# A change to a kernel

A Trainium2 kernel in raw Bass. Each change is traced through the code before it is run; then its result is given, and at the end why.

## The kernel

This version passes the check below. Parts that the changes do not touch are left out, as marked.

~~~python
from contextlib import ExitStack
import numpy as np
import concourse.bass as bass
from concourse import mybir
F32 = mybir.dt.float32
F32R = mybir.dt.float32r
F16 = mybir.dt.float16
BF16 = mybir.dt.bfloat16
I32 = mybir.dt.int32
ALU = mybir.AluOpType
ACT = mybir.ActivationFunctionType
AX = mybir.AxisListType
P = 128
HEAD = 32
HG = P // HEAD
CHUNK = 512
EPS = 1e-5
FILL = -1e9
def after(eng, semaphore, count):
    if not isinstance(count, int) or count > 0:
        eng.wait_ge(semaphore, count)
def build(nc, x, ctx, mask, g_xattn, g_ffn, w_q, w_kv, w_proj, b_proj, g_x, b_x, g_kv, b_kv,
          ln_gamma, ln_beta, fc1_q, fc1_scales, fc1_bias, fc2_q, fc2_scales, fc2_bias, out):
    B, S, D = x.shape
    KEYS = ctx.shape[1]
    F = fc1_q.shape[1]
    KB = D // P
    FB = F // P
    TT = CHUNK // P
    NCHUNK = B * S // CHUNK
    SCALE = HEAD ** -0.5
    assert B == 2 and KEYS == P and KB == HG and FB % 4 == 0 and NCHUNK % 2 == 0
# ... lines 33 to 35 left out
    x1_dram = nc.dram_tensor("x1_dram", (B, S, D), F32, kind="Internal").ap()
# ... lines 37 to 40 left out
    def sems(scope, *names):
        return [scope.enter_context(nc.semaphore(n)) for n in names]
    with ExitStack() as whole:
        def sb(name, shape, dt, scope=whole):
            return scope.enter_context(nc.sbuf_tensor(name, shape, dt))
        ident = sb("ident", [P, P], F32)
        cols = sb("cols", [P, 6 * KB + FB], F32)
        gx_c, bx_c, gkv_c, bkv_c, lng_c, lnb_c = (cols[:, KB * n:KB * n + KB] for n in range(6))
        b1_c = cols[:, 6 * KB:6 * KB + FB]
        gates = sb("gates", [P, 2], F32)
        half_gate = sb("half_gate", [P, 1], F32)
        expo = sb("expo", [P, 2, TT], F32)
        eps = sb("eps", [P, TT], F32)
        pause = sb("pause", [P, 1], F32)
        pool_pause, act_pause = sb("pool_pause", [P, 1], F32), sb("act_pause", [P, 1], F32)
        b2_rows = sb("b2_rows", [P, D], F32)
        x_in, x_norm = sb("x_in", [P, TT, D], F32), sb("x_norm", [P, TT, D], F32)
        xt_f = [sb(f"xt_f{n}", [P, CHUNK], F32) for n in range(2)]
        xt_hi = [sb(f"xt_hi{n}", [P, KB, CHUNK], F32R) for n in range(2)]
        xt_lo = [sb(f"xt_lo{n}", [P, KB, CHUNK], F32R) for n in range(2)]
# ... lines 61 to 66 stand in the diff
        x1_stored = [whole.enter_context(nc.semaphore(f"x1_stored{n}")) for n in range(2)]
        with ExitStack() as raw:
            s1_raw, q1_raw, s2_raw, q2_raw = (
# ... lines 70 to 75 stand in the diff
            eng.dma_start(s1_raw[:, n, :, :], fc1_scales[:, cols].partition_broadcast(P)).then_inc(w1_loaded[n], 16)
        with ExitStack() as attn:
            def ab(name, shape, dt):
                return sb(name, shape, dt, attn)
            wq_hi = ab("wq_hi", [P, KB, D], F32R)
            wp_hi, wp_lo = ab("wp_hi", [P, KB, D], F32R), ab("wp_lo", [P, KB, D], F32R)
            v_parts = [ab(f"v{n}", [P, B, D], BF16) for n in range(3)]
# ... lines 83 to 90 stand in the diff
        feed_forward(nc, locals())
def split_product(nc, out, stationary, moving, blocks=None):
    n = len(stationary)
    for k in blocks or range(n):
# ... lines 95 to 99 left out
def attention(nc, env):
    g = env.get
    eps, pause, pool_pause, x1_stored = g("eps"), g("pause"), g("pool_pause"), g("x1_stored")
    (wq_hi, wq_lo, wp_hi, wp_lo, k_hi, k_lo, v_parts, fill_col, minus_row, ones16, bp_rows, max_row, ident, expo,
     gx_c, bx_c, gkv_c, bkv_c, x_chunks, x_tiles, x1_tiles, ctx, mask, cols, gates, half_gate, b2_rows) = (g(n) for n in (
         "wq_hi", "wq_lo", "wp_hi", "wp_lo", "k_hi", "k_lo", "v_parts", "fill_col", "minus_row", "ones16", "bp_rows",
# ... lines 106 to 111 stand in the diff
    vectors = [g(n) for n in ("g_x", "b_x", "g_kv", "b_kv", "ln_gamma", "ln_beta", "fc1_bias")]
    NV = 6 * KB + FB
    UNITS = NCHUNK * KB
    PER = 2 * KB
# ... lines 116 to 118 left out
    with ExitStack() as scope:
        def sb(name, shape, dt):
            return scope.enter_context(nc.sbuf_tensor(name, shape, dt))
        def sem(name):
            return scope.enter_context(nc.semaphore(name))
# ... lines 124 to 130 stand in the diff
            vec_rows = tmp("vec_rows", [NV, P], F32)
            ctx_sb = tmp("ctx_sb", [P, B, D], F32)
            ctx_t = tmp("ctx_t", [P, KB, B * KEYS], F32)
            mask_rows = tmp("mask_rows", [P, B * KEYS], I32)
            mask_col = tmp("mask_col", [P, B], I32)
            wkv = tmp("wkv", [P, KB, 2 * D], F32)
            wq_raw, wp_raw = tmp("wq_raw", [P, KB, D], F32), tmp("wp_raw", [P, KB, D], F32)
            valid, masked = tmp("valid", [P, B * KEYS], F32), tmp("masked", [P, B * KEYS], F32)
            n_valid, some_valid, divisor, inv_divisor, fill_a, var_eps, ctx_r = (
                tmp(n, [P, B], F32) for n in ("n_valid", "some_valid", "divisor", "inv_divisor", "fill_a",
                                              "c_var_eps", "c_rstd"))
            k_sum, k_mean = tmp("k_sum", [P, KB, B], F32), tmp("k_mean", [P, KB, B], F32)
            v_rest = tmp("v_rest", [P, B, D], F32)
            minus_f = tmp("minus_f", [P, HG, KEYS], F32)
            ctx_bn, ctx_mv = tmp("c_stats", [P, B, 6], F32), tmp("c_mean_var", [P, B, 2], F32)
            k_full = tmp("k_full", [P, KB, B * KEYS], F32)
        p_f = [sb(f"p_f{n}", [P, CHUNK], F32) for n in range(HG)]
        p_hi = [sb(f"p_hi{n}", [P, CHUNK], F16) for n in range(HG)]
        p_lo = [sb(f"p_lo{n}", [P, CHUNK], F16) for n in range(HG)]
        inv_den = sb("inv_den", [P, CHUNK], F32)
        o_f = [sb(f"o_f{n}", [P, CHUNK], F32) for n in range(2)]
        o_hi = [sb(f"o_hi{n}", [P, KB, CHUNK], F32R) for n in range(2)]
        o_lo = [sb(f"o_lo{n}", [P, KB, CHUNK], F32R) for n in range(2)]
        x_res = [sb(f"x_res{n}", [P, D], F32) for n in range(2)]
        x1_out = [sb(f"x1_out{n}", [P, D], F32) for n in range(2)]
        def psum(name):
            return scope.enter_context(nc.psum_tensor(name, [P, 512], F32))
# ... lines 158 to 175 left out
        (stats_some, stats_ready, ln_step, rstd_ready, norm_ready, xt_turned, xt_f_ready, xt_hi_ready, xt_lo_ready,
         q_done, q_f_ready, q_hi_ready, q_lo_ready, max_done, max_taken, max_turned, max_row_ready, s_done,
         p_f_ready, p_hi_ready, p_lo_dve, p_lo_pool, pv_done, den_inv, o_f_ready, o_hi_ready, o_lo_ready,
         proj_done, x1_ready, res_biased) = (sem(n) for n in (
# ... lines 180 to 184 left out
        def real(i, k, n):
            return not isinstance(i, int) or 0 <= PER * i + k < n
# ... lines 187 to 196 left out
        def load_vectors(eng, which):
            for n in which:
                v, at = vectors[n], n * KB
                eng.dma_start(vec_rows[at:at + v.shape[0] // P, :], v.rearrange("(n p) -> n p", p=P)).then_inc(vec_loaded, 16)
# ... lines 201 to 204 left out
        def _(sp):
            def load_x(i, c):
                if real(i, KB * c, UNITS + KB):
# ... lines 208 to 214 left out
                    sp.dma_start(x_in[:, :, :], source).then_inc(x_loaded, 16)
# ... lines 216 to 238 left out
            def load_weights():
                w_kv = g("w_kv").rearrange("(k p) n -> p k n", p=P)
                sp.dma_start(wkv[:, :, 0:D], w_kv[:, :, 0:D]).then_inc(wk_loaded, 16)
                sp.dma_start(wq_raw[:, :, :], g("w_q").rearrange("(k p) n -> p k n", p=P)).then_inc(wq_loaded, 16)
                sp.dma_start(wkv[:, :, D:2 * D], w_kv[:, :, D:2 * D]).then_inc(wv_loaded, 16)
# ... lines 244 to 248 left out
        def _(pe):
# ... lines 250 to 288 left out
            def weighted_values(i, k):
                v, b, m = PER * i + k, (k // KB) % 2, k % KB
                after(pe, p_hi_ready, HG * (v + 1))
                after(pe, p_lo_dve, HG // 2 * (v + 1))
                after(pe, p_lo_pool, HG // 2 * (v + 1))
                after(pe, o_f_ready, v)
                terms = [(v_parts[0], p_hi), (v_parts[1], p_hi), (v_parts[2], p_hi), (v_parts[0], p_lo), (v_parts[1], p_lo)]
                for n, (part, probs) in enumerate(terms):
                    for j in range(HG):
                        h = HG * m + j
                        nc.tensor.matmul(ps_o[HEAD * j:HEAD * (j + 1), :], part[:, b, h * HEAD:(h + 1) * HEAD], probs[j][:, :],
                                         start=(n == 0), stop=(n == len(terms) - 1))
                for n, probs in enumerate((p_hi, p_lo)):
                    for j in range(HG):
                        last = nc.tensor.matmul(ps_den[HEAD * j:HEAD * (j + 1), :], ones16[:, :], probs[j][:, :],
# ... lines 304 to 309 left out
                after(pe, x1_ready, job - AHEAD - 5)
                for t in range(TT):
                    last = nc.tensor.transpose(ps_xp[:, t * P:(t + 1) * P], x_norm[:, t, n * P:(n + 1) * P], ident[:, :])
                last.then_inc(xt_turned, 1)
# ... lines 314 to 322 stand in the diff
                tokens = slice(t * P, (t + 1) * P)
                last = split_product(nc, proj_bank(i, k)[:, :], [(o_hi[c][:, n, tokens], o_lo[c][:, n, tokens]) for n in range(KB)],
                                     [(wp_hi[:, n, :], wp_lo[:, n, :]) for n in range(KB)], blocks)
                if KB - 1 in blocks:
                    last.then_inc(proj_done, 1)
            def step(i, k):
                first, second = range(KB // 2), range(KB // 2, KB)
                if real(i, k + 1, UNITS):
                    scores_for_max(i, k + 1, (0, 1))
                if real(i, k + 2, UNITS):
                    queries(i, k + 2, first)
                if real(i, k + 1, UNITS):
                    scores_for_max(i, k + 1, (2, 3))
                if real(i, k + 2, UNITS):
                    queries(i, k + 2, second)
                if real(i, k + AHEAD, UNITS + KB):
                    turn_x(i, k + AHEAD)
                if real(i, k - 1, UNITS):
                    weighted_values(i, k - 1)
                if real(i, k + 1, UNITS):
                    turn_maxima(i, k + 1)
# ... lines 344 to 349 stand in the diff
                    scores(i, k, 2)
                    scores(i, k, 3)
                if real(i, k - 5, UNITS):
                    project(i, k - 5, second)
            def turn_context():
# ... lines 355 to 358 left out
                for k in range(KB):
                    if k >= 2:
                        pe.wait_ge(ctx_t_ready, k - 1)
                    for b in range(B):
# ... lines 363 to 366 left out
            def keys(m):
                pe.wait_ge(wk_loaded, 16)
                for k in range(KB):
                    last = nc.tensor.matmul(ps_k[m][:, 0:B * KEYS], wkv[:, k, m * P:(m + 1) * P], ctx_t[:, k, :],
# ... lines 371 to 393 left out
            def second_keys():
                pe.wait_ge(k_hi_ready, B)
            def second_keys_lo():
                pe.wait_ge(k_lo_ready, B)
# ... lines 398 to 404 left out
        def _(act):
            def take_queries(i, k):
# ... lines 407 to 409 left out
                nc.scalar.activation(q_hi[k % 4][:, :], ps_qm[:, :], ACT.Identity, scale=SCALE).then_inc(q_hi_ready, 1)
                after(act, q_lo_ready, v - 1)
                nc.scalar.activation(q_f[k % 2][:, :], ps_qm[:, :], ACT.Identity, scale=SCALE).then_inc(q_f_ready, 1)
            def probabilities(i, k, j):
# ... lines 414 to 419 left out
                nc.scalar.activation(p_f[j][:, :], ps_s[j % 2][:, :], ACT.Exp, bias=fill_col[:, b:b + 1]).then_inc(p_f_ready, 1)
                after(act, pv_done, v)
                nc.scalar.activation(p_hi[j][:, :], ps_s[j % 2][:, :], ACT.Exp, bias=fill_col[:, b:b + 1]).then_inc(p_hi_ready, 1)
            def take_x(i, k):
# ... lines 424 to 427 left out
                nc.scalar.activation(xt_hi[k // KB % 2][:, n, :], ps_xp[:, :], ACT.Identity, bias=shift[:, n:n + 1],
                                     scale=gain[:, n:n + 1]).then_inc(xt_hi_ready, 1)
                after(act, xt_lo_ready, job - 1)
                nc.scalar.activation(xt_f[n % 2][:, :], ps_xp[:, :], ACT.Identity, bias=shift[:, n:n + 1],
                                     scale=gain[:, n:n + 1]).then_inc(xt_f_ready, 1)
            def take_maxima(i, k):
                v = PER * i + k
                after(act, max_turned, v + 1)
                after(act, s_done, HG * (v - 1))
                nc.scalar.copy(max_row[k % 2][0:HG, :], ps_qm[0:HG, :]).then_inc(max_row_ready, 1)
            def outputs_hi(i, k):
                v, c, m = PER * i + k, (k // KB) % 2, k % KB
                after(act, o_f_ready, v + 1)
                after(act, proj_done, KB * (2 * i + k // KB - 1))
                nc.scalar.copy(o_hi[c][:, m, :], o_f[k % 2][:, :]).then_inc(o_hi_ready, 1)
            def step(i, k):
# ... lines 444 to 447 left out
                if real(i, k + 1, UNITS):
                    take_maxima(i, k + 1)
                if real(i, k, UNITS):
                    for j in range(HG):
# ... lines 452 to 457 stand in the diff
                act.dma_start(gates[:, 1:2], g("g_ffn").partition_broadcast(P)).then_inc(gate_loaded, 16)
                act.dma_start(mask_rows[:, :], mask.rearrange("b k -> (b k)").partition_broadcast(P)).then_inc(mask_loaded, 16)
                for b in range(B):
                    act.dma_start(mask_col[:, b:b + 1], mask[b, :].rearrange("(k a) -> k a", a=1)).then_inc(mask_loaded, 16)
# ... lines 462 to 464 left out
                nc.scalar.mul(half_gate[:, :], gates[:, 1:2], 0.5).then_inc(tanh_ready, 1)
                act.wait_ge(cols_ready, 1)
                for k in range(KB):
                    act.wait_ge(ctx_turned, k + 1)
                    nc.scalar.activation(ctx_t[:, k, :], ps_ctx[k % 2][:, 0:B * KEYS], ACT.Identity,
                                         bias=bkv_c[:, k:k + 1], scale=gkv_c[:, k:k + 1]).then_inc(ctx_t_ready, 1)
            def query_weights():
                act.wait_ge(wq_loaded, 16)
                nc.scalar.copy(wq_hi[:, :, :], wq_raw[:, :, :]).then_inc(wq_hi_ready, 1)
            def projection_weights():
                act.wait_ge(minus_ready, 1)
                act.wait_ge(wp_loaded, 16)
                nc.scalar.activation(wp_raw[:, :, :], wp_raw[:, :, :], ACT.Identity, scale=gates[:, 0:1]).then_inc(wp_scaled, 1)
                act.wait_ge(wp_scaled, 1)
                nc.scalar.copy(wp_hi[:, :, :], wp_raw[:, :, :]).then_inc(wp_hi_ready, 1)
                act.wait_ge(bias_loaded, 32)
                nc.scalar.activation(bp_rows[:, :], bp_rows[:, :], ACT.Identity, scale=gates[:, 0:1]).then_inc(bias_scaled, 1)
                nc.scalar.activation(b2_rows[:, :], b2_rows[:, :], ACT.Identity, scale=half_gate[:, :])
            def values_first_part():
                for b in range(B):
                    act.wait_ge(v_done, b + 1)
                    nc.scalar.copy(v_parts[0][:, b, :], ps_v[b][:, :]).then_inc(v_first, 1)
            def values_second_part():
                for b in range(B):
                    act.wait_ge(v_rest_ready, b + 1)
                    nc.scalar.copy(v_parts[1][:, b, :], v_rest[:, b, :]).then_inc(v_second, 1)
            def second_keys_hi():
                act.wait_ge(k_hi_ready, 1)
                for j in range(HG):
# ... lines 494 to 499 stand in the diff
        def _(dve):
            def take_max(i, k, tiles):
                v = PER * i + k
                after(dve, max_turned, v - 1)
                for t in tiles:
                    after(dve, max_done, TT * v + t + 1)
                    nc.vector.reduce_max(maxima[k % 2][:, t, :], ps_max[t % 2][:, :].rearrange("p (j n) -> p j n", j=HG),
# ... lines 507 to 512 left out
            def normalise(i, k):
                v = PER * i + k
                after(dve, o_hi_ready, v - 1)
                after(dve, o_lo_ready, v - 1)
                after(dve, den_inv, v + 1)
                nc.vector.tensor_tensor(o_f[k % 2][:, :], ps_o[:, :], inv_den[:, :], ALU.mult).then_inc(o_f_ready, 1)
            def probabilities_lo(i, k, j):
                v = PER * i + k
                if isinstance(i, int) and v == 0 and j == 0:
                    dve.wait_ge(setup_over, 2)
                after(dve, p_f_ready, HG * v + j + 1)
                after(dve, p_hi_ready, HG * v + j + 1)
                nc.vector.tensor_tensor(p_lo[j][:, :], p_f[j][:, :], p_hi[j][:, :], ALU.subtract).then_inc(p_lo_dve, 1)
            def add_residual(i, k):
                tile = PER * i + k
                after(dve, proj_done, tile + 1)
# ... lines 529 to 531 left out
                nc.vector.tensor_tensor(x1_out[k % 2][:, :], proj_bank(i, k)[:, :], x_res[k % 2][:, :], ALU.add).then_inc(x1_ready, 1)
            def row_stats(i, c):
# ... lines 534 to 537 left out
                for t in range(TT):
                    nc.vector.bn_stats(stats[:, t, :], x_in[:, t, :]).then_inc(stats_some, 1)
# ... lines 540 to 545 left out
            def normalise_rows(i, c):
# ... lines 547 to 552 left out
                for t in range(TT):
                    nc.vector.tensor_scalar(x_norm[:, t, :], x_in[:, t, :], mean_var[:, t, 0:1], ln_r[:, t:t + 1],
                                            ALU.subtract, ALU.mult).then_inc(norm_ready, 1)
            def step(i, k):
# ... lines 557 to 565 left out
                    normalise_rows(i, k // KB + 2)
                if real(i, k - 1, UNITS):
                    invert_sums(i, k - 1)
                if real(i, k, UNITS):
                    probabilities_lo(i, k, 0)
# ... lines 571 to 576 stand in the diff
                ins.then_inc(dve_step, 1)
                dve.wait_ge(dve_step, done[0])
            def context_rows():
                nc.vector.memset(k_hi[:, :, :, :, :].bitcast(F32), 0.0)
                dve.wait_ge(ctx_loaded, 16)
                for b in range(B):
                    last = nc.vector.bn_stats(ctx_bn[:, b, :], ctx_sb[:, b, :])
                link(last)
                for b in range(B):
# ... lines 586 to 588 left out
                for b in range(B):
                    last = nc.vector.tensor_scalar(ctx_sb[:, b, :], ctx_sb[:, b, :], ctx_mv[:, b, 0:1], ctx_r[:, b:b + 1],
                                                   ALU.subtract, ALU.mult)
# ... lines 592 to 594 left out
            def masks():
                dve.wait_ge(mask_loaded, 16 * (1 + B))
                nc.vector.tensor_scalar(masked[:, :], mask_rows[:, :], 0.0, None, ALU.is_equal)
                link(nc.vector.tensor_scalar(valid[:, :], mask_rows[:, :], 0.0, None, ALU.not_equal))
                link(nc.vector.reduce_sum(n_valid[:, :], valid[:, :].rearrange("p (b k) -> p b k", b=B), AX.X))
# ... lines 600 to 602 left out
                link(nc.vector.tensor_scalar(fill_a[:, :], mask_col[:, :], 0.0, FILL, ALU.is_equal, ALU.mult))
                nc.vector.tensor_tensor(fill_col[:, :], fill_a[:, :], some_valid[:, :], ALU.mult).then_inc(fill_ready, 1)
            def key_parts():
                dve.wait_ge(wq_hi_ready, 1)
                half = slice(0, KB // 2)
                nc.vector.tensor_tensor(wq_lo[:, half, :], wq_raw[:, half, :], wq_hi[:, half, :].bitcast(F32),
                                        ALU.subtract).then_inc(wq_lo_ready, 1)
# ... lines 610 to 613 left out
            def key_means():
                dve.wait_ge(k_taken, KB)
                link(nc.vector.reduce_sum(k_sum[:, :, :], k_full[:, :, :].rearrange("p m (b k) -> p m b k", b=B), AX.X))
                for b in range(B):
                    last = nc.vector.tensor_scalar(k_mean[:, :, b], k_sum[:, :, b], inv_divisor[:, b:b + 1], None, ALU.mult)
                link(last)
                for m in range(KB):
                    for b in range(B):
                        keys = slice(b * KEYS, (b + 1) * KEYS)
                        last = nc.vector.scalar_tensor_tensor(
                            out=k_full[:, m, keys], in0=masked[:, keys], scalar=k_mean[:, m, b:b + 1],
                            in1=k_full[:, m, keys], op0=ALU.mult, op1=ALU.add)
                link(last)
                for j in range(HG):
                    at = slice(HEAD * j, HEAD * (j + 1))
                    last = nc.vector.tensor_copy(k_hi[at, 0, :, j, :], k_full[at, :, 0:KEYS])
                last.then_inc(k_hi_ready, 1)
            def keys_lo(b):
                dve.wait_ge(k_hi_ready, b + 1)
                dve.wait_ge(k_zeroed, 1)
                for j in range(HG):
                    at = slice(HEAD * j, HEAD * (j + 1))
                    last = nc.vector.tensor_tensor(k_lo[at, b, :, j, :], k_full[at, :, b * KEYS:(b + 1) * KEYS],
                                                   k_hi[at, b, :, j, :].bitcast(F32), ALU.subtract)
                last.then_inc(k_lo_ready, 1)
            def value_parts():
                for b in range(B):
                    dve.wait_ge(v_first, b + 1)
                    nc.vector.tensor_tensor(v_rest[:, b, :], ps_v[b][:, :], v_parts[0][:, b, :], ALU.subtract).then_inc(v_rest_ready, 1)
                for b in range(B):
                    dve.wait_ge(v_second, b + 1)
# ... lines 645 to 650 stand in the diff
        def _(pool):
            def queries_lo(i, k):
                v = PER * i + k
                after(pool, q_f_ready, v + 1)
                after(pool, s_done, HG * (v - 3))
                nc.gpsimd.tensor_tensor(q_lo[k % 4][:, :], q_f[k % 2][:, :], q_hi[k % 4][:, :].bitcast(F32),
                                        ALU.subtract).then_inc(q_lo_ready, 1)
            def bias_residual(i, k):
                tile = PER * i + k
                after(pool, res_loaded[k % 2], 8 * (tile - k % 2) + 16)
                nc.gpsimd.tensor_tensor(x_res[k % 2][:, :], x_res[k % 2][:, :], bp_rows[:, :], ALU.add).then_inc(res_biased, 1)
            def outputs_lo(i, k):
                v, c, m = PER * i + k, (k // KB) % 2, k % KB
                after(pool, o_hi_ready, v + 1)
                after(pool, proj_done, KB * (2 * i + k // KB - 1))
                nc.gpsimd.tensor_tensor(o_lo[c][:, m, :], o_f[k % 2][:, :], o_hi[c][:, m, :].bitcast(F32),
                                        ALU.subtract).then_inc(o_lo_ready, 1)
            def x_lo(i, k):
# ... lines 669 to 671 left out
                nc.gpsimd.tensor_tensor(xt_lo[c % 2][:, n, :], xt_f[n % 2][:, :], xt_hi[c % 2][:, n, :].bitcast(F32),
                                        ALU.subtract).then_inc(xt_lo_ready, 1)
            def probabilities_lo(i, k, j):
                v = PER * i + k
                if isinstance(i, int) and v == 0 and j == 2:
                    pool.wait_ge(setup_over, 2)
                after(pool, p_f_ready, HG * v + j + 1)
                after(pool, p_hi_ready, HG * v + j + 1)
                nc.gpsimd.tensor_tensor(p_lo[j][:, :], p_f[j][:, :], p_hi[j][:, :], ALU.subtract).then_inc(p_lo_pool, 1)
            def row_scales(i, c):
# ... lines 682 to 687 left out
                nc.gpsimd.tensor_tensor(ln_a[:, :], var, eps[:, :], ALU.add).then_inc(ln_step, 1)
# ... lines 689 to 691 left out
                nc.gpsimd.tensor_tensor(ln_b[:, :], var, ln_r1[:, :], ALU.mult).then_inc(ln_step, 1)
                after(pool, ln_step, 6 * chunk + 3)
                nc.gpsimd.tensor_tensor(ln_c[:, :], ln_b[:, :], ln_r1[:, :], ALU.mult).then_inc(ln_step, 1)
                after(pool, ln_step, 6 * chunk + 4)
                nc.gpsimd.tensor_tensor(ln_a[:, :], ln_c[:, :], eps[:, :], ALU.add).then_inc(ln_step, 1)
# ... lines 697 to 699 left out
                nc.gpsimd.tensor_tensor(ln_r[:, :], ln_r1[:, :], ln_r2[:, :], ALU.mult).then_inc(rstd_ready, 1)
# ... lines 701 to 724 left out
            def constants():
# ... lines 726 to 735 left out
                nc.gpsimd.tensor_tensor(ctx_r[:, :], var_eps[:, :], expo[:, 0, 0:B], ALU.pow).then_inc(ctx_rstd, 1)
            def maxima_constants():
# ... lines 738 to 740 left out
                link(nc.gpsimd.affine_select(out=minus_f[:, :, :], in_=minus_f[:, :, :], compare_op=ALU.not_equal,
                                             fill=-1.0, base=0, pattern=[[-1, HG], [0, KEYS]], channel_multiplier=1))
                nc.gpsimd.tensor_copy(minus_row[:, :, :], minus_f[:, :, :]).then_inc(minus_ready, 1)
            def query_weights_lo():
                pool.wait_ge(wq_hi_ready, 1)
                for k in range(KB // 2, KB):
                    last = nc.gpsimd.tensor_tensor(wq_lo[:, k, :], wq_raw[:, k, :], wq_hi[:, k, :].bitcast(F32), ALU.subtract)
                last.then_inc(wq_lo_ready, 1)
            def projection_weights_lo():
                row_scales(0, 1)
                pool.wait_ge(wp_hi_ready, 1)
                for k in range(KB):
                    last = nc.gpsimd.tensor_tensor(wp_lo[:, k, :], wp_raw[:, k, :], wp_hi[:, k, :].bitcast(F32), ALU.subtract)
                last.then_inc(wp_lo_ready, 1)
                nc.gpsimd.memset(pool_pause[:, :], 0.0).then_inc(setup_over, 1)
            def first_outputs():
                pool.wait_ge(bias_scaled, 1)
                pool.wait_ge(k_lo_ready, B)
            every_step(pool, step, {-8: constants, -6: maxima_constants, -4: query_weights_lo, -2: projection_weights_lo,
                              4: first_outputs})
def feed_forward(nc, env):
    g = env.get
    eps, pause, act_pause = g("eps"), g("pause"), g("act_pause")
    (gates, half_gate, expo, b2_rows, ident, lng_c, lnb_c, b1_c, x1_chunks, out_chunks, fc2_q, fc2_scales, s1_raw, q1_raw,
     s2_raw, q2_raw, load_w1, w1_loaded, w2_loaded) = (g(n) for n in (
# ... lines 766 to 771 stand in the diff
    LAG = 2
    PER = 2 * FB
# ... lines 774 to 790 stand in the diff
        ps_h = [psum("ps_h0"), psum("ps_h1")]
        ps_z = [psum(f"ps_z{t}") for t in range(TT)]
# ... lines 793 to 804 stand in the diff
            with eng.Fori(1, LOOPS - 1) as i:
                for k in range(PER):
                    step(i, k)
            for k in range(PER + LAG + 1):
                step(LOOPS - 1, k)
        def real(i, k):
# ... lines 811 to 832 stand in the diff
            def load_w2(n):
                blocks = slice(GROUP * n, GROUP * (n + 1))
                sp.dma_start(q2_raw[:, blocks, :], fc2_q.rearrange("(f p) d -> p f d", p=P)[:, blocks, :])\
                    .then_inc(w2_loaded[n], 16)
# ... lines 837 to 844 stand in the diff
                if f == LOAD and real(i, FB * (c + 1)):
                    chunk = 2 * i + c + 1
                    if isinstance(i, int) and i == 0 and c == 0:
                        for stored in g("x1_stored"):
# ... lines 849 to 852 left out
                    sp.dma_start(x1[(c + 1) % 2][:, :, :], source)\
                        .then_inc(x1_loaded[(c + 1) % 2], 16)
                if f == EVACUATE and real(i, FB * (c - 1)):
# ... lines 856 to 858 left out
                    after(sp, out_ready, TT * (chunk + 1))
                    sp.dma_start(target, x1[(c - 1) % 2][:, :, :]).then_inc(out_stored[(c - 1) % 2], 16)
# ... lines 861 to 864 left out
        def _(pe):
            def hidden(i, k):
                s, c, f = PER * i + k, (k // FB) % 2, k % FB
                if isinstance(i, int) and i == 0 and k < FB:
                    after(pe, w1_ready, k // 2 + 1)
                if f == 0:
                    after(pe, h_hi_ready, KB * (2 * i + k // FB))
                    after(pe, h_lo_ready, KB * (2 * i + k // FB))
                after(pe, y_f_ready, s - 1)
                cols = slice(f % GROUP * P, (f % GROUP + 1) * P)
                split_product(nc, ps_y[f % 2][:, :], [(w1_hi[:, f // GROUP, n, cols], w1_lo[:, f // GROUP, n, cols]) for n in range(KB)],
                              [(ht_hi[c][:, n, :], ht_lo[c][:, n, :]) for n in range(KB)]).then_inc(y_done, 1)
            def sums(i, k):
                s, f = PER * i + k, k % FB
                if isinstance(i, int) and i == 0 and k < FB:
                    after(pe, w2_ready, k // 2 + 1)
                after(pe, y_hi_ready, s + 1)
                after(pe, y_lo_ready, s + 1)
                for t in range(TT):
                    if f == 0:
                        after(pe, out_ready, TT * (2 * i + k // FB - 1) + t + 1)
                    tokens = slice(t * P, (t + 1) * P)
                    hi, lo = y_hi[f % 4][:, tokens], y_lo[f % 4][:, tokens]
                    nc.tensor.matmul(ps_z[t][:, :], hi, w2_hi[:, f, :], start=(f == 0), stop=False)
                    nc.tensor.matmul(ps_z[t][:, :], hi, w2_lo[:, f, :], start=False, stop=False)
                    last = nc.tensor.matmul(ps_z[t][:, :], lo, w2_hi[:, f, :], start=False, stop=(f == FB - 1))
                last.then_inc(z_used, 1)
# ... lines 892 to 903 left out
                if TURN <= k % FB < TURN + KB:
                    turn_h(i, k // FB + 1, k % FB - TURN)
                if real(i, k - LAG):
                    sums(i, k - LAG)
# ... lines 908 to 920 stand in the diff
                    after(act, y_done, s + 1)
# ... lines 922 to 929 stand in the diff
                    after(act, h_turned, job + 1)
                    after(act, h_hi_ready, job - 1)
                    after(act, h_lo_ready, job - 1)
                    nc.scalar.activation(ht_f[n % 2][:, :], ps_h[n % 2][:, :], ACT.Identity, bias=lnb_c[:, n:n + 1],
                                         scale=lng_c[:, n:n + 1]).then_inc(h_f_ready, 1)
            nc.scalar.activation(act_pause[:, :], half_gate[:, :], ACT.Silu)
            every_step(act, step)
        @block.vector
        def _(dve):
            def split_hidden(i, k):
                s, f = PER * i + k, k % FB
                if isinstance(i, int) and s == 0:
                    for stored in g("x1_stored"):
                        dve.wait_ge(stored, 16 * TT * NCHUNK // 2)
                after(dve, y_f_ready, s + 1)
                after(dve, z_used, s - 3)
                nc.vector.tensor_copy(y_hi[f % 4][:, :], y_f[f % 2][:, :]).then_inc(y_hi_ready, 1)
                after(dve, y_hi_ready, s + 1)
                nc.vector.tensor_tensor(y_lo[f % 4][:, :], y_f[f % 2][:, :], y_hi[f % 4][:, :].bitcast(F32),
                                        ALU.subtract).then_inc(y_lo_ready, 1)
            def split_h(i, c, n):
                chunk = 2 * i + c
                after(dve, h_f_ready, KB * (chunk - 1) + n + 1)
                after(dve, y_done, FB * (chunk - 1))
                nc.vector.tensor_copy(ht_hi[c % 2][:, n, :], ht_f[n % 2][:, :]).then_inc(h_hi_ready, 1)
                after(dve, h_hi_ready, KB * (chunk - 1) + n + 1)
                nc.vector.tensor_tensor(ht_lo[c % 2][:, n, :], ht_f[n % 2][:, :], ht_hi[c % 2][:, n, :].bitcast(F32),
                                        ALU.subtract).then_inc(h_lo_ready, 1)
            def take_sums(i, c):
                chunk = 2 * i + c
                after(dve, z_used, FB * (chunk + 1))
                after(dve, base_ready, TT * (chunk + 1))
# ... lines 962 to 987 stand in the diff
                if f == STATS:
                    after(dve, x1_loaded[b], 16 * (i + (c + 1) // 2 + b))
                    after(dve, stats_ready, chunk - 1)
                    for t in range(TT):
                        nc.vector.bn_stats(stats[:, t, :], x1[b][:, t, :]).then_inc(stats_some, 1)
# ... lines 993 to 998 left out
                if f == NORM:
# ... lines 1000 to 1002 left out
                    for t in range(TT):
                        nc.vector.tensor_scalar(x1_norm[:, t, :], x1[b][:, t, :], mean_var[:, t, 0:1], ln_r[:, t:t + 1],
                                                ALU.subtract, ALU.mult).then_inc(norm_ready, 1)
                if TURN <= f < TURN + KB:
                    split_h(i, c + 1, f - TURN)
                if f == BASE:
                    for t in range(TT):
                        after(dve, norm_ready, TT * (chunk - 1) + t + 1)
                        nc.vector.scalar_tensor_tensor(out=x1[b][:, t, :], in0=x1_norm[:, t, :], scalar=u_scale[:, t:t + 1],
                                                       in1=x1[b][:, t, :], op0=ALU.mult, op1=ALU.add).then_inc(sum_ready, 1)
            every_step(dve, step)
        @block.gpsimd
        def _(pool):
            def step(i, k):
# ... lines 1017 to 1020 left out
                if f == SCALES:
# ... lines 1022 to 1026 left out
                    nc.gpsimd.tensor_tensor(ln_a[:, :], var, eps[:, :], ALU.add).then_inc(ln_step, 1)
# ... lines 1028 to 1030 left out
                    nc.gpsimd.tensor_tensor(ln_b[:, :], var, ln_r1[:, :], ALU.mult).then_inc(ln_step, 1)
                    after(pool, ln_step, steps + 3)
                    nc.gpsimd.tensor_tensor(ln_c[:, :], ln_b[:, :], ln_r1[:, :], ALU.mult).then_inc(ln_step, 1)
                    after(pool, ln_step, steps + 4)
                    nc.gpsimd.tensor_tensor(ln_a[:, :], ln_c[:, :], eps[:, :], ALU.add).then_inc(ln_step, 1)
# ... lines 1036 to 1040 left out
                    nc.gpsimd.tensor_tensor(ln_r[:, :], ln_r1[:, :], ln_r2[:, :], ALU.mult).then_inc(scales_ready, 1)
                if f == BASE:
                    for t in range(TT):
                        after(pool, sum_ready, TT * chunk + t + 1)
                        nc.gpsimd.tensor_tensor(x1[b][:, t, :], x1[b][:, t, :], b2_rows[:, :], ALU.add).then_inc(base_ready, 1)
# ... lines 1046 to 1063 left out
~~~

## The check

Each version is built for the chip and then run in the instruction-level simulator with its race detector on. The run must end, and the outputs must be finite and agree with the reference within bounds. A version can fail by a data race, a semaphore race, a deadlock, NaN or inf, wrong values, a read of memory that it has not written, or a refusal by the build. The simulator fills memory that was never written with NaN and refuses most reads of bytes that still belong to an earlier tile.

## Change 1, to the kernel above

~~~diff
--- before.py
+++ after.py
@@ -61,6 +61,9 @@
         stats, mean_var = sb("x_stats", [P, TT, 6], F32), sb("x_mean_var", [P, TT, 2], F32)
         ln_a, ln_r1, ln_b, ln_c, ln_r2, ln_s2, ln_r, u_scale = (
             sb(n, [P, TT], F32) for n in ("ln_a", "ln_r1", "ln_b", "ln_c", "ln_r2", "ln_s2", "ln_r", "u_scale"))
+        fill_col = sb("fill_col", [P, B], F32)
+        ones16 = sb("ones16", [P, HEAD], BF16)
+        maxima = [sb(f"maxima{n}", [P, TT, HG], F32) for n in range(2)]
         GROUP = 4
         w1_loaded, w2_loaded = ([whole.enter_context(nc.semaphore(f"w{w}_loaded{n}")) for n in range(FB // GROUP)]
                                 for w in (1, 2))
@@ -70,6 +73,55 @@
                 raw.enter_context(nc.sbuf_tensor(name, shape, dt)) for name, shape, dt in (
                     ("s1_raw", [P, FB // GROUP, KB, GROUP * P], F32), ("q1_raw", [P, FB // GROUP, KB, GROUP * P], I32),
                     ("s2_raw", [P, FB, D], F32), ("q2_raw", [P, FB, D], I32)))
+        with ExitStack() as later:
+            def fb(name, shape, dt):
+                return sb(name, shape, dt, later)
+            w1_hi, w1_lo = (fb(n, [P, FB // GROUP, KB, GROUP * P], F32R) for n in ("w1_hi", "w1_lo"))
+            w2_hi, w2_lo = fb("w2_hi", [P, FB, D], F32R), fb("w2_lo", [P, FB, D], F32R)
+            x1_1 = fb("x1_1", [P, TT, D], F32)
+            w_f = [fb(f"w_f{n}", [P, 2 * D], F32) for n in range(2)]
+            y_f = [fb(f"y_f{n}", [P, CHUNK], F32) for n in range(2)]
+            y_hi = [fb(f"y_hi{n}", [P, CHUNK], F32R) for n in range(4)]
+            y_lo = [fb(f"y_lo{n}", [P, CHUNK], F32R) for n in range(4)]
+        w_steps = {-2: (0, 0)}
+        for n in range(FB // 2):
+            w_steps[2 * n] = (1, n)
+            if n > 0:
+                w_steps[2 * n - 3] = (0, n)
+        w_order = [w_steps[k] for k in sorted(w_steps)]
+        w_ready, w_hi_ready, w1_ready, w2_ready = (
+            whole.enter_context(nc.semaphore(n)) for n in ("w_ready", "w_hi_ready", "w1_ready", "w2_ready"))
+        def w_parts(w, n):
+            at = w_order.index((w, n))
+            if w == 0:
+                first = 2 * n % GROUP * P
+                parts = [a[:, 2 * n // GROUP, :, first:first + 2 * P] for a in (w1_hi, w1_lo, s1_raw, q1_raw)]
+                full = w_f[at % 2][:, :].rearrange("p (k c) -> p k c", k=KB)
+            else:
+                parts = [a[:, 2 * n:2 * (n + 1), :] for a in (w2_hi, w2_lo, s2_raw, q2_raw)]
+                full = w_f[at % 2][:, :].rearrange("p (f d) -> p f d", f=2)
+            return (*parts, full, at)
+        def weights_hi(act, w, n):
+            hi, lo, scales, integers, full, at = w_parts(w, n)
+            after(act, w_ready, at + 1)
+            if w == 0:
+                nc.scalar.copy(hi, full).then_inc(w_hi_ready, 1)
+            else:
+                nc.scalar.activation(hi, full, ACT.Identity, scale=half_gate[:, :]).then_inc(w_hi_ready, 1)
+        def weights(dve, w, n):
+            hi, lo, scales, integers, full, at = w_parts(w, n)
+            after(dve, (w1_loaded, w2_loaded)[w][2 * n // GROUP], 32)
+            if at >= 2:
+                before, m = w_order[at - 2]
+                after(dve, (w1_ready, w2_ready)[before], m + 1)
+            nc.vector.scalar_tensor_tensor(out=full, in0=integers, scalar=-128.0, in1=scales,
+                                           op0=ALU.add, op1=ALU.mult).then_inc(w_ready, 1)
+            after(dve, w_hi_ready, at + 1)
+            if w == 0:
+                nc.vector.tensor_tensor(lo, full, hi.bitcast(F32), ALU.subtract).then_inc(w1_ready, 1)
+            else:
+                nc.vector.scalar_tensor_tensor(out=lo, in0=full, scalar=half_gate[:, :], in1=hi.bitcast(F32),
+                                               op0=ALU.mult, op1=ALU.subtract).then_inc(w2_ready, 1)
         def load_w1(eng, n):
             cols = slice(GROUP * P * n, GROUP * P * (n + 1))
             eng.dma_start(q1_raw[:, n, :, :], fc1_q.rearrange("(k p) f -> p k f", p=P)[:, :, cols]).then_inc(w1_loaded[n], 16)
@@ -83,8 +135,6 @@
             minus_row = ab("minus_row", [P, HG, KEYS], F32R)
             wq_lo = ab("wq_lo", [P, KB, D], F32R)
             k_hi, k_lo = (ab(n, [P, B, KB, HG, KEYS], F32R) for n in ("k_hi", "k_lo"))
-            fill_col = ab("fill_col", [P, B], F32)
-            ones16 = ab("ones16", [P, HEAD], BF16)
             bp_rows = ab("bp_rows", [P, D], F32)
             max_row = [ab(f"max_row{n}", [P, CHUNK], F32R) for n in range(2)]
             attention(nc, locals())
@@ -106,6 +156,7 @@
          "max_row", "ident", "expo", "gx_c", "bx_c", "gkv_c", "bkv_c", "x_chunks", "x_tiles", "x1_tiles", "ctx", "mask",
          "cols", "gates", "half_gate", "b2_rows"))
     B, D, KB, FB, TT, KEYS, NCHUNK, SCALE = (g(n) for n in ("B", "D", "KB", "FB", "TT", "KEYS", "NCHUNK", "SCALE"))
+    maxima = g("maxima")
     (x_in, x_norm, xt_f, xt_hi, xt_lo, stats, mean_var, ln_a, ln_r1, ln_b, ln_c, ln_r2, ln_s2, ln_r, u_scale, lng_c, lnb_c,
      x1_chunks) = (g(n) for n in ("x_in", "x_norm", "xt_f", "xt_hi", "xt_lo", "stats", "mean_var", "ln_a", "ln_r1", "ln_b",
                                   "ln_c", "ln_r2", "ln_s2", "ln_r", "u_scale", "lng_c", "lnb_c", "x1_chunks"))
@@ -124,7 +175,6 @@
         q_f = [sb(f"q_f{n}", [P, CHUNK], F32) for n in range(2)]
         q_hi = [sb(f"q_hi{n}", [P, CHUNK], F32R) for n in range(4)]
         q_lo = [sb(f"q_lo{n}", [P, CHUNK], F32R) for n in range(4)]
-        maxima = [sb(f"maxima{n}", [P, TT, HG], F32) for n in range(2)]
         with ExitStack() as early:
             def tmp(name, shape, dt):
                 return early.enter_context(nc.sbuf_tensor(name, shape, dt))
@@ -314,9 +364,9 @@
             def project(i, k, blocks):
                 tile, c, t = PER * i + k, (k // KB) % 2, k % KB
                 chunk = 2 * i + k // KB
+                after(pe, o_hi_ready, KB * chunk + max(blocks) + 1)
+                after(pe, o_lo_ready, KB * chunk + max(blocks) + 1)
                 if 0 in blocks:
-                    after(pe, o_hi_ready, KB * (chunk + 1))
-                    after(pe, o_lo_ready, KB * (chunk + 1))
                     after(pe, x1_ready, tile if real(i, k + KB - 1, UNITS) else tile - 1)
                     turned = tile + 5 + AHEAD + 1
                     after(pe, xt_f_ready, min(turned, UNITS + KB) if isinstance(i, int) else turned)
@@ -344,6 +394,12 @@
                 if real(i, k, UNITS):
                     scores(i, k, 0)
                     scores(i, k, 1)
+                if real(i, k - 5, UNITS) and not real(i, k - 5 + KB, UNITS):
+                    if k % 2:
+                        for blocks in (first, second):
+                            project(i, k - 5, blocks)
+                            project(i, k - 4, blocks)
+                    return
                 if real(i, k - 5, UNITS):
                     project(i, k - 5, first)
                 if real(i, k, UNITS):
@@ -452,6 +508,8 @@
                         probabilities(i, k, j)
                 if real(i, k - 1, UNITS):
                     outputs_hi(i, k - 1)
+                if isinstance(i, int):
+                    last_steps(PER * i + k)
             def small_loads():
                 load_vectors(act, range(5, len(vectors)))
                 act.dma_start(gates[:, 0:1], g("g_xattn").partition_broadcast(P)).then_inc(gate_loaded, 16)
@@ -494,6 +552,9 @@
                     at = slice(HEAD * j, HEAD * (j + 1))
                     last = nc.scalar.copy(k_hi[at, 1, :, j, :], k_full[at, :, KEYS:2 * KEYS])
                 last.then_inc(k_hi_ready, 1)
+            def last_steps(u):
+                if u in (UNITS + 1, UNITS + 2):
+                    g("weights_hi")(act, 0, u - UNITS - 1)
             every_step(act, step, {-8: small_loads, -5: query_weights, -2: projection_weights, -1: values_first_part,
                                    0: values_second_part, 1: second_keys_hi})
         @block.vector
@@ -571,6 +632,8 @@
                     probabilities_lo(i, k, 1)
                 if real(i, k - 1, UNITS):
                     normalise(i, k - 1)
+                if isinstance(i, int):
+                    last_steps(PER * i + k)
             done = [0]
             def link(ins):
                 done[0] += 1
@@ -645,6 +708,10 @@
                     last = nc.vector.tensor_tensor(v_parts[2][:, b, :], v_rest[:, b, :], v_parts[1][:, b, :], ALU.subtract)
                 last.then_inc(v_ready, 1)
                 nc.vector.memset(pause[:, :], 0.0).then_inc(setup_over, 1)
+            def last_steps(u):
+                if u in (UNITS + 1, UNITS + 2):
+                    dve.wait_ge(proj_done, UNITS - KB)
+                    g("weights")(dve, 0, u - UNITS - 1)
             every_step(dve, step, {-8: context_rows, -7: masks, -4: lambda: [key_parts(), key_means()], -3: lambda: keys_lo(0),
                                    0: value_parts, 3: lambda: keys_lo(1)})
         @block.gpsimd
@@ -766,6 +833,10 @@
          "gates", "half_gate", "expo", "b2_rows", "ident", "lng_c", "lnb_c", "b1_c", "x1_chunks", "out_chunks",
          "fc2_q", "fc2_scales", "s1_raw", "q1_raw", "s2_raw", "q2_raw", "load_w1", "w1_loaded", "w2_loaded"))
     x1_norm, ht_f, ht_hi, ht_lo = (g(n) for n in ("x_norm", "xt_f", "xt_hi", "xt_lo"))
+    (w1_hi, w1_lo, w2_hi, w2_lo, y_f, y_hi, y_lo, w_steps, weights, weights_hi, w1_ready, w2_ready) = (g(n) for n in (
+        "w1_hi", "w1_lo", "w2_hi", "w2_lo", "y_f", "y_hi", "y_lo", "w_steps", "weights", "weights_hi", "w1_ready",
+        "w2_ready"))
+    x1 = [g("x_in"), g("x1_1")]
     stats, mean_var, ln_a, ln_r1, ln_b, ln_c, ln_r2, ln_s2, ln_r, u_scale = (
         g(n) for n in ("stats", "mean_var", "ln_a", "ln_r1", "ln_b", "ln_c", "ln_r2", "ln_s2", "ln_r", "u_scale"))
     D, KB, FB, TT, NCHUNK, GROUP = (g(n) for n in ("D", "KB", "FB", "TT", "NCHUNK", "GROUP"))
@@ -774,17 +845,8 @@
     STEPS = NCHUNK * FB
     LOOPS = STEPS // PER
     with ExitStack() as scope:
-        def sb(name, shape, dt):
-            return scope.enter_context(nc.sbuf_tensor(name, shape, dt))
         def sem(name):
             return scope.enter_context(nc.semaphore(name))
-        w1_hi, w1_lo = (sb(n, [P, FB // GROUP, KB, GROUP * P], F32R) for n in ("w1_hi", "w1_lo"))
-        w2_hi, w2_lo = sb("w2_hi", [P, FB, D], F32R), sb("w2_lo", [P, FB, D], F32R)
-        x1 = [g("x_in"), sb("x1_1", [P, TT, D], F32)]
-        w_f = [sb(f"w_f{n}", [P, 2 * D], F32) for n in range(2)]
-        y_f = [sb(f"y_f{n}", [P, CHUNK], F32) for n in range(2)]
-        y_hi = [sb(f"y_hi{n}", [P, CHUNK], F32R) for n in range(4)]
-        y_lo = [sb(f"y_lo{n}", [P, CHUNK], F32R) for n in range(4)]
         def psum(name):
             return scope.enter_context(nc.psum_tensor(name, [P, 512], F32))
         ps_y = [psum("ps_y0"), psum("ps_y1")]
@@ -793,12 +855,10 @@
         x1_loaded = [sem("x1_loaded0"), sem("x1_loaded1")]
         out_stored = [sem("out_stored0"), sem("out_stored1")]
         (stats_some, stats_ready, ln_step, scales_ready, norm_ready, sum_ready, base_ready, h_turned, h_f_ready,
-         h_hi_ready, h_lo_ready, y_done, y_f_ready, y_hi_ready, y_lo_ready, z_used, out_ready, w_ready, w_hi_ready,
-         w1_ready, w2_ready) = (
+         h_hi_ready, h_lo_ready, y_done, y_f_ready, y_hi_ready, y_lo_ready, z_used, out_ready) = (
             sem(n) for n in ("f_stats_some", "f_stats_ready", "f_ln_step", "f_scales_ready", "f_norm_ready",
                              "sum_ready", "base_ready", "h_turned", "h_f_ready", "h_hi_ready", "h_lo_ready", "y_done",
-                             "y_f_ready", "y_hi_ready", "y_lo_ready", "z_used", "out_ready", "w_ready",
-                             "w_hi_ready", "w1_ready", "w2_ready"))
+                             "y_f_ready", "y_hi_ready", "y_lo_ready", "z_used", "out_ready"))
         def every_step(eng, step):
             for k in range(-2, PER):
                 step(0, k)
@@ -811,22 +871,6 @@
             return not isinstance(i, int) or 0 <= PER * i + k < STEPS
         LOAD, STATS, SCALES, NORM, TURN, BASE = 3, 6, 7, 8, 10, 14
         EVACUATE = LAG
-        PIECES = FB // 2
-        w_steps = {}
-        for n in range(PIECES):
-            w_steps[2 * n - 3 if n else -2] = (0, n)
-            w_steps[2 * n] = (1, n)
-        w_order = [w_steps[k] for k in sorted(w_steps)]
-        def w_parts(w, n):
-            at = w_order.index((w, n))
-            if w == 0:
-                first = 2 * n % GROUP * P
-                parts = [a[:, 2 * n // GROUP, :, first:first + 2 * P] for a in (w1_hi, w1_lo, s1_raw, q1_raw)]
-                whole = w_f[at % 2][:, :].rearrange("p (k c) -> p k c", k=KB)
-            else:
-                parts = [a[:, 2 * n:2 * (n + 1), :] for a in (w2_hi, w2_lo, s2_raw, q2_raw)]
-                whole = w_f[at % 2][:, :].rearrange("p (f d) -> p f d", f=2)
-            return (*parts, whole, at)
         block = scope.enter_context(nc.Block())
         @block.sync
         def _(sp):
@@ -837,8 +881,9 @@
                 sp.dma_start(s2_raw[:, blocks, :], fc2_scales[blocks, :].partition_broadcast(P)).then_inc(w2_loaded[n], 16)
             def step(i, k):
                 c, f = k // FB, k % FB
-                if isinstance(i, int) and i == 0 and k == -2:
-                    for n in range(FB // GROUP):
+                if isinstance(i, int) and i == 0 and k in (-2, LOAD + 1):
+                    half = FB // GROUP // 2
+                    for n in range(half) if k == -2 else range(half, 2 * half):
                         if n > 0:
                             load_w1(sp, n)
                         load_w2(n)
@@ -908,13 +953,6 @@
             every_step(pe, step)
         @block.scalar
         def _(act):
-            def weights_hi(w, n):
-                hi, lo, scales, integers, whole, at = w_parts(w, n)
-                after(act, w_ready, at + 1)
-                if w == 0:
-                    nc.scalar.copy(hi, whole).then_inc(w_hi_ready, 1)
-                else:
-                    nc.scalar.activation(hi, whole, ACT.Identity, scale=half_gate[:, :]).then_inc(w_hi_ready, 1)
             def step(i, k):
                 if real(i, k):
                     s, f = PER * i + k, k % FB
@@ -922,8 +960,8 @@
                     after(act, y_hi_ready, s - 1)
                     after(act, y_lo_ready, s - 1)
                     nc.scalar.activation(y_f[f % 2][:, :], ps_y[f % 2][:, :], ACT.Silu, bias=b1_c[:, f:f + 1]).then_inc(y_f_ready, 1)
-                if isinstance(i, int) and i == 0 and k in w_steps:
-                    weights_hi(*w_steps[k])
+                if isinstance(i, int) and i == 0 and k in w_steps and k >= 0:
+                    weights_hi(act, *w_steps[k])
                 if TURN <= k % FB < TURN + KB and real(i, FB * (k // FB + 1)):
                     n = k % FB - TURN
                     job = KB * (2 * i + k // FB) + n
@@ -962,26 +1000,14 @@
                 for t in range(TT):
                     out_t = x1[c % 2][:, t, :]
                     nc.vector.tensor_tensor(out_t, ps_z[t][:, :], out_t, ALU.add).then_inc(out_ready, 1)
-            def weights(w, n):
-                hi, lo, scales, integers, whole, at = w_parts(w, n)
-                after(dve, (w1_loaded, w2_loaded)[w][2 * n // GROUP], 32)
-                after(dve, (w1_ready, w2_ready)[w_order[at - 2][0]], w_order[at - 2][1] + 1 if at >= 2 else 0)
-                nc.vector.scalar_tensor_tensor(out=whole, in0=integers, scalar=-128.0, in1=scales,
-                                               op0=ALU.add, op1=ALU.mult).then_inc(w_ready, 1)
-                after(dve, w_hi_ready, at + 1)
-                if w == 0:
-                    nc.vector.tensor_tensor(lo, whole, hi.bitcast(F32), ALU.subtract).then_inc(w1_ready, 1)
-                else:
-                    nc.vector.scalar_tensor_tensor(out=lo, in0=whole, scalar=half_gate[:, :], in1=hi.bitcast(F32),
-                                                   op0=ALU.mult, op1=ALU.subtract).then_inc(w2_ready, 1)
             def step(i, k):
                 c, f = k // FB, k % FB
                 if f == EVACUATE and real(i, FB * (c - 1)):
                     take_sums(i, c - 1)
                 if real(i, k):
                     split_hidden(i, k)
-                if isinstance(i, int) and i == 0 and k in w_steps:
-                    weights(*w_steps[k])
+                if isinstance(i, int) and i == 0 and k in w_steps and k >= 0:
+                    weights(dve, *w_steps[k])
                 if not real(i, FB * (c + 1)):
                     return
                 chunk, b = 2 * i + c + 1, (c + 1) % 2
~~~

### Trace

1. Hunks in order.
- Build scope: `fill_col`, `ones16`, `maxima` move into `whole`.
- A closed scope `later` allocates `w1_hi` through `y_lo`. `w_steps`, `w_order`, four semaphores, `w_parts`, `weights_hi` and `weights` move into build.
- The attn scope loses two tensors, and attention takes `maxima` from env.
- `project` waits per block half. The PE `step` pairs the last four projections.
- ACT and DVE gain `last_steps`.
- feed_forward takes the tensors, functions and semaphores from env. The sync loads split between k = -2 and k = `LOAD + 1`. The weight pieces there keep only k >= 0.

2. Layout. `raw` closes before `later` opens, so both start at the same offset, as attn also does. Do live bytes collide? The assert gives KB = 4, so D = 512; FB is not printed, and 16 is taken here. Each of the four raw tensors is then 32 KiB, and `w1_hi`, `w1_lo`, `w2_hi`, `w2_lo` lie over `s1_raw`, `q1_raw`, `s2_raw`, `q2_raw`, with equal shapes. Next come `x1_1` at 128–136 KiB, `w_f` at 136–144, `y_f` at 144–148, `y_hi` at 148–156 and `y_lo` at 156–164.

3. Attention at the same base, in KiB: `wq_hi` 0–8, `wp_hi` and `wp_lo` to 24, `v_parts` to 30, `minus_row` to 32, `wq_lo` 32–40, `k_hi` and `k_lo` to 72, `bp_rows` to 74, `max_row` to 78, `q_f` to 82, `q_hi` and `q_lo` to 98, `p_f` to 106, `p_hi` and `p_lo` to 114, `inv_den` to 116, `o_f` to 120, `o_hi` to 136, `o_lo` to 152. So `w_f` covers exactly `o_lo[0]`. Group 0 of the raw fc1 weights covers exactly `wq_hi` and `wq_lo`. With the three small tensors moved out, the boundaries are exact.

4. Space. The fixed tensors before the change sum to about 56,300 bytes and the feed-forward ones to 167,936, about 224,230 in all. The change adds 8 + 64 + 128 = 200 bytes, giving about 224,430 against 229,376 active bytes. The Trainium skill's SBUF page puts about 208 KiB as usable after the descriptor scratch; the passing version with FB = 16 already exceeds that figure, so the builder's exact limit is not printed. The growth is 200 bytes plus padding.

5. Is `w_order` right for two fc1 pieces first? For n = 1, `w_steps[2 * n - 3]` is key -1. Sorted: -2:(0,0), -1:(0,1), 0:(1,0), 1:(0,2), 2:(1,1). So `weights(dve, 0, 0)` has at = 0 and `weights(dve, 0, 1)` has at = 1, using `w_f[0]` and `w_f[1]`. Both skip the reuse wait. Feed-forward starts at k = 0 with at = 2 and waits `w1_ready` >= 1, then at = 3 waits `w1_ready` >= 2. No piece is lost or doubled.

6. May DVE overwrite `o_lo[0]` at u = UNITS+1? NCHUNK is even, so the last chunk uses index 1, and `o_lo[0]` last serves tiles up to UNITS-5. `dve.wait_ge(proj_done, UNITS - KB)` is met by the increment of tile UNITS-5. PE waited `o_lo_ready` before those reads, so Pool's writes are ordered too. Closed.

7. Pieces against each other. Piece 0 takes columns 0–255 of group 0, piece 1 columns 256–511. DVE reads q and s and increments `w_ready`; ACT waits at+1, writes hi over s and increments `w_hi_ready`; DVE waits for that and writes lo over q. The wait `w1_loaded[0]` >= 32 covers both DMAs, two increments of 16. The call of `load_w1` for n = 0 stands in lines left out; if the sync queue issued it behind the last stores, DVE could wait for ever. No printed line shows that.

8. `project` waits. For blocks (0, 1) the count is KB*chunk+2, for (2, 3) it is KB*chunk+4. Block n is produced by unit KB*chunk+n, in order on ACT and Pool. Each read of `o_hi[c][:, n, ...]` and `o_lo` is covered. For chunk 0 the counts are 2 and 4, and the final chunk's second half waits UNITS.

9. Paired tail. The branch needs u-5 real and u-1 >= UNITS, so u = UNITS+1 to UNITS+4. PER is 8, hence k is odd at UNITS+1 and UNITS+3: tiles UNITS-4 with UNITS-3, then UNITS-2 with UNITS-1. All four are covered, and the early return skips only `scores`, not real there. With a register i, `real` is true and the branch is not built.

10. The two full-height groups that a pair holds open at once must use different banks; the PSUM page says a second `first_mm` clears the first's bits in a shared bank and quadrant. `proj_bank` is left out. The old wait for tile UNITS-3 is `x1_ready` >= tile-1, leaving tile UNITS-4 possibly unread; that is consistent only with a separate bank for the two. Tile UNITS-2 waits UNITS-3, and UNITS-1 waits UNITS-2, which suits two alternating banks.

11. Does the looser wait expose the second bank? First halves now need only two blocks of the last chunk. If the second bank were `ps_s`, PE already waited `p_hi_ready` HG*UNITS in `weighted_values` of unit UNITS-1 at step UNITS. If it were `ps_max` or `ps_qm`, their readers precede those scores. With `ps_o` or `ps_den`, the old wait for block 3 implied `normalise`, and the wait for `x1_ready` still does, since that residual follows `normalise` on DVE. The bank itself is unprinted, so which case holds stays open.

12. Cycles. DVE at UNITS+1 waits for tile UNITS-5, projected at PE step UNITS. That needs `x1_ready` UNITS-5, which comes from an earlier residual. PE's tail needs residuals that DVE issues after the weights, but the first piece needs nothing from that tail, and the second, behind the residual of tile UNITS-4, needs only the first pair, which waits for no residual later than tile UNITS-5. ACT's `weights_hi` follows its `outputs_hi`, so the last `o_hi` is out first.

13. Feed-forward loads. With four groups, k = -2 loads 0 and 1, k = 4 loads 2 and 3. DVE first needs group 2 at k = 5 for (0,4), and (1,4) comes at k = 8. The sync queue passes the `x1_stored` wait at k = 3, which rests on attention's stores only. No cycle forms, and the destinations hold untouched raw bytes.

14. Names. `weights`, `weights_hi`, `w_steps`, `x1_1` and `maxima` are locals of build before `attention(nc, locals())`. The removed feed-forward `sb` has no printed user left. The operands are those of the removed functions, on the same engines.

15. Weighing. No printed line gives a certain fault. The riskiest access is DVE's write of `w_f` over `o_lo[0]`, closed by `dve.wait_ge(proj_done, UNITS - KB)`. The bank named by `proj_bank` and the place of the first `load_w1` remain unseen. The forecast is a pass.

Verdict before the run: it passes the check (chance of passing: 73 in 100).

### Result

The version passed the check.

## Why change 1 passed

A near version failed with a data race:

~~~text
RaceCondition: Single-core race (core 0)
WRITE(o_hi1) without proper synchronization with prior op WRITE(w_f0) which is DVE instruction #451, but this WRITE is only synchronized with DVE instructions through #449.
Prior Instruction I-5264 : DVE TensorScalarPtr wait:S[w1_loaded0]>=32 out=[dt.float32@w_f0_set:[[1024, 128], [1, 1024]]] in=[dt.int32@q1_raw_set:[[8192, 128], [512, 4], [1, 256]], -128, dt.float32@s1_raw_set:[[8192, 128], [512, 4], [1, 256]]] op0=AluOpType.add reverse0=False op1=AluOpType.mult reverse1=False apply_transpose=False is_tensor_scalar_addr=False is_scalar_tensor_tensor=True is_tensor_tensor_scan=False negate_second_output=False  update:S[w_ready]++1
[cut]
~~~

From that version to this one:

~~~diff
--- before.py
+++ after.py
@@ -63,4 +63,5 @@
             sb(n, [P, TT], F32) for n in ("ln_a", "ln_r1", "ln_b", "ln_c", "ln_r2", "ln_s2", "ln_r", "u_scale"))
         fill_col = sb("fill_col", [P, B], F32)
+        ones16 = sb("ones16", [P, HEAD], BF16)
         maxima = [sb(f"maxima{n}", [P, TT, HG], F32) for n in range(2)]
         GROUP = 4
@@ -135,5 +136,4 @@
             wq_lo = ab("wq_lo", [P, KB, D], F32R)
             k_hi, k_lo = (ab(n, [P, B, KB, HG, KEYS], F32R) for n in ("k_hi", "k_lo"))
-            ones16 = ab("ones16", [P, HEAD], BF16)
             bp_rows = ab("bp_rows", [P, D], F32)
             max_row = [ab(f"max_row{n}", [P, CHUNK], F32R) for n in range(2)]
@@ -882,6 +882,7 @@
             def step(i, k):
                 c, f = k // FB, k % FB
-                if isinstance(i, int) and i == 0 and k == -2:
-                    for n in range(FB // GROUP):
+                if isinstance(i, int) and i == 0 and k in (-2, LOAD + 1):
+                    half = FB // GROUP // 2
+                    for n in range(half) if k == -2 else range(half, 2 * half):
                         if n > 0:
                             load_w1(sp, n)
~~~

The easiest place to break is where `w_f`, now written while attention still runs, lies over attention's buffers. Besides `w1_loaded[0]`, which counts the raw loads, the first write of `weights(dve, 0, 0)` waits only for `dve.wait_ge(proj_done, UNITS - KB)`. That count covers index 0 of `o_hi` and `o_lo`; the last chunk, index 1, is still being written. So `w_f0` must touch index 0 alone.

The addresses ensure it. The message's stride of 8192 elements confirms FB = 16, so `w_f` occupies 136–144 KiB from the common base. With `fill_col`, `ones16` and `maxima` in `whole`, `o_hi1` occupies 128–136 and `o_lo0` 136–144.

In the near version `ones16` (32 BF16, 64 bytes) still stood in `attn`. It pushes later tensors up, so `o_hi1` ends 64 bytes inside `w_f0`, in block 3. The message names that pair: `WRITE(o_hi1)` against `WRITE(w_f0)`, DVE #451, ordered only through #449. #449 is likely the last `normalise`, for which `outputs_hi` waits through `o_f_ready`; nothing orders that copy with the later `w_f0` write. `ones16 = sb(...)` in `whole` removes the overlap.

The deciding rule comes from the code and the message: writes to shared bytes by two engines need a semaphore order or a barrier between them, or the buffers must not share bytes.

On a chip. No chip run of this version is shown, and a pass in the simulator leaves that open.

The trace in hindsight. The forecast was right. Step 3 decided it, with "the boundaries are exact"; step 6 added the wait for `o_lo[0]`. Step 15 named that wait but not the `o_hi1` neighbour.

Step 9, "skips only `scores`", is false: the return also skips `project(i, k - 5, first)` and `project(i, k - 5, second)`, whose tiles the pairs do. Step 13, "untouched raw bytes", is false: by step 3, group 2 of `s1_raw` at 16–24 KiB lay over `wp_lo`.

Steps 10 and 11 guessed at `proj_bank`; step 7 left the first `load_w1` open. The pass settles those doubts, and that the space of step 4 suffices, for this build only.

To carry over. When a change writes one scope's buffers while an overlapping scope is still running, add up both layouts to the byte, small tensors included, and check that each overlapped buffer is one the writer's wait covers.
